# A change to a kernel

A Trainium2 kernel in raw Bass. Each change is traced through the code before it is run; then its result is given, and at the end why.

## The inputs

From the reference program:

~~~python
kernel_name = 'mk_xattn_seq_d1_seqx_r4_95ed9b'
~~~

The reference program's inputs, by name, type and shape:

~~~text
x: float32 [4, 512, 512]
ctx_2048: float32 [4, 512, 512]
mask_BxS2_bf1: bool [4, 512]
L0_xattn_ln1_w: float32 [512]
L0_xattn_ln1_b: float32 [512]
L0_xattn_q_w: float32 [512, 512]
L0_xattn_q_b: float32 [512]
L0_xattn_k_w: float32 [512, 512]
L0_xattn_k_b: float32 [512]
L0_xattn_v_w: float32 [512, 512]
L0_xattn_v_b: float32 [512]
L0_xattn_cproj_w: float32 [512, 512]
L0_xattn_cproj_b: float32 [512]
L0_xattn_ln2_w: float32 [512]
L0_xattn_ln2_b: float32 [512]
L0_xattn_fc_w: float32 [512, 2048]
L0_xattn_fc_b: float32 [2048]
L0_xattn_proj_w: float32 [2048, 512]
L0_xattn_proj_b: float32 [512]
~~~

## The kernel

This version passes the check below. Parts that the changes do not touch are left out, as marked.

~~~python
import concourse.bass as bass
from concourse import mybir
from contextlib import ExitStack
def cross_attention_block(nc: bass.Bass, x, ctxT, mask, vecs, q_w, k_w, v_w, c_w, c_b, fc_w, pj_w, pj_b, out):
    F32 = mybir.dt.float32
    R = mybir.dt.float32r
    U8 = mybir.dt.uint8
    ALU = mybir.AluOpType
    ACT = mybir.ActivationFunctionType
    AX = mybir.AxisListType
    B = 4
    SCALE = 1.0 / float(32 ** 0.5)
    EPS = 1e-5
    NS = 16
    NF = 16
    NI = 4 * NS
    NJ = B * NF
    ctx = ExitStack()
    with ctx:
        def sb(name, shape, dt):
            return ctx.enter_context(nc.sbuf_tensor(name, shape, dt))
        BIG = sb("BIG", [128, 24576], R)
        with nc.sbuf_tensor("WK", [128, 8192], R) as WK:
            pass
        with nc.sbuf_tensor("Pt", [128, 6, 2, 512], F32) as Pt, nc.sbuf_tensor("HN", [128, 4, 512], F32) as HN:
            pass
        SLX = sb("SLX", [128, 8192], R)
        with nc.sbuf_tensor("RAWY", [128, 2, 4, 512], F32) as RAWY:
            pass
        YT0 = sb("YT0", [128, 2, 4, 512], R)
        with nc.sbuf_tensor("V", [128, 16, 512], F32) as V:
            pass
        RW = sb("RW", [128, 2, 1024], F32)
        YT1 = sb("YT1", [128, 2, 4, 512], R)
        HR = sb("HR", [128, 2, 2, 512], R)
        R0 = sb("R0", [128, 4, 512], F32)
        R1 = sb("R1", [128, 4, 512], F32)
        R2 = sb("R2", [128, 4, 512], F32)
        FU = sb("FU", [128, 2, 512], F32)
        ident = sb("ident", [128, 128], F32)
        ones = sb("ones", [128, 32], F32)
        cbt = sb("cbt", [128, 512], F32)
        cols = sb("cols", [128, 28 + NF], F32)
# ... lines 44 to 49 left out
        mh = sb("mh", [128, 4], F32)
        mx = sb("mx", [128, 2, 16], F32)
        rc = sb("rc", [128, 16], F32)
        mT = sb("mT", [16, 128], R)
        def part(base, off, k):
            return base[:, off:off + 2048].rearrange("p (k n) -> p k n", k=k)
        WV = [part(BIG, i * 2048, 4) for i in range(2)]
        WKQ = [part(WK, i * 2048, 4) for i in range(4)]
        CT = [[part(BIG, 4096 + (2 * i + s) * 2048, 4) for s in range(2)] for i in range(2)]
        XT = [[part(BIG, 12288 + (2 * i + s) * 2048, 4) for s in range(2)] for i in range(2)]
        QK = [BIG[:, 20480 + i * 1024:20480 + (i + 1) * 1024].rearrange("p (s n) -> p s n", s=2) for i in range(4)]
        WC = [part(BIG, 20480 + i * 2048, 4) for i in range(2)]
        STK = [[part(BIG, 4096 * i + s * 2048, 4) for s in range(2)] for i in (1, 3, 2)]
        AT = [part(BIG, 16384 + s * 2048, 4) for s in range(2)]
        YT = [YT0, YT1]
        LN = [HN, R0, R0, R0]
        PLACE = [(BIG, 0), (BIG, 1), (BIG, 6), (BIG, 7), (BIG, 4), (BIG, 5), (SLX, 0), (SLX, 1), (BIG, 2), (BIG, 3),
                 (SLX, 2), (BIG, 8), (BIG, 9), (BIG, 10), (BIG, 11), (SLX, 3)]
        def slab(f):
            base, n = PLACE[f]
            return [base[:, 2048 * n + i * 512:2048 * n + (i + 1) * 512] for i in range(4)]
        ps = [ctx.enter_context(nc.psum_tensor(f"ps{i}", [128, 2, 512], F32)) for i in range(4)]
        def bank(i):
            return ps[i // 2][:, i % 2, :]
        qs = nc.dram_tensor("qs", (NS, 2, 4, 32, 512), F32, kind="Internal").ap()
        ks = nc.dram_tensor("ks", (NS, 2, 4, 32, 512), F32, kind="Internal").ap()
        hd = nc.dram_tensor("hd", (16, 128, 512), F32, kind="Internal").ap()
        mk = nc.dram_tensor("mk", (B, 512), F32, kind="Internal").ap()
        on = nc.dram_tensor("on", (1, 512), F32, kind="Internal").ap()
        xv = x.rearrange("b (c p) n -> b p c n", p=128)
        cv = ctxT.rearrange("b (k p) n -> b p k n", p=128)
        ov = out.rearrange("b (c p) n -> (b c) p n", p=128)
        def kp(w):
            return w.rearrange("(k p) n -> p k n", p=128)
        raw = [RAWY[:, 0], RAWY[:, 1], R0[:, :, :], R1[:, :, :]]
        RAW_X = [(3, 0), (2, 1), (0, 2), (2, 2)]
        RAW_C = [(1, 0), (1, 1), (3, 1), (1, 2)]
        S = {}
        for name in ("cst",
                     "p_pj", "p_tr", "p_ra", "p_rb", "p_pv", "p_sm", "p_cp", "p_ym", "p_fc", "p_pr",
                     "a_hi", "a_v", "a_qh", "a_xh", "a_ra", "a_pv", "a_ab", "a_ah", "a_wc", "a_g",
                     "v_hi", "v_lo", "v_bn", "v_ag", "v_ve", "v_nm", "v_mf", "v_fu", "v_ql", "v_rb", "v_t1", "v_rc",
                     "v_t2", "v_at", "v_wc", "v_ac", "v_sh", "v_sl", "v_hh", "v_hl", "v_o", "v_cp",
                     "g_rs", "g_lo", "g_xl", "g_ac", "g_al", "g_xc", "g_sl", "g_hb",
                     "d_vec", "d_m8", "d_mk", "d_on", "d_cb", "d_pb", "d_wc", "d_m"):
            S[name] = ctx.enter_context(nc.semaphore("s_" + name))
        for name, n in (("d_st", 3), ("d_qk", 4), ("d_xr", 4), ("d_hd", 4), ("d_h", 4), ("d_hb", 4), ("d_o", 4), ("d_w", 2)):
            for i in range(n):
                S[f"{name}{i}"] = ctx.enter_context(nc.semaphore(f"s_{name}{i}"))
        for i, parts in enumerate((4, 4, 2, 2)):
            for h in range(parts):
                S[f"d_raw{i}{h}"] = ctx.enter_context(nc.semaphore(f"s_d_raw{i}{h}"))
        class Lane:
            def __init__(self, eng):
                self.eng = eng
                self.met = {}
            def wait_ge(self, name, n):
                if self.met.get(name, 0) < n:
                    self.eng.wait_ge(S[name], n)
                    self.met[name] = n
        def evicted(u):
            b, n = divmod(u, 12)
            return ("a_v", 4 * b + n + 1) if n < 4 else ("v_ql", 8 * b + n - 3)
        def proj_bank(u):
            return 4 + (u + 1) % 4 if u < 44 else 6 + (u + 1) % 2
        def plan_maxima():
            rows, done, due = [], 24, []
            for s in range(NS):
                for kc in range(4):
                    for _ in range(4):
                        tile = None
                        if done < 16 * NS and (done < 16 * (s + 2) or kc >= 2):
                            tile = done
                            done += 1
# ... lines 124 to 129 left out
                        rows.append((tile, turn))
            return rows
        MAXIMA = plan_maxima()
        def plan_rings():
            a, b = {("mt", 0): 0}, {("s1", n): n for n in range(24)}
            for i in range(NI):
# ... lines 136 to 145 left out
                if i in (40, 44, 48, 52):
                    b[("yt", (i - 40) // 4)] = len(b)
            return a, b
        RA, RB = plan_rings()
        NA, NB = len(RA), len(RB)
        def added(i, hp):
            m = i // 2
            if hp and m >= 27:
                return "v_ac", m - 26
            return "g_ac", 2 * m + hp + 1 if m < 27 else m + 28
        def lows(f):
            return ("v_sl", 2 * f - 2) if 2 <= f < 5 else ("g_sl", 2 * f + 2 if f < 2 else 2 * f - 4)
        def stacked(s):
            return 32 + 112 * (s // 3 + 1)
        def last_s2(s):
            return RA[("s2", 4 * s + 3, 3)] + 1
        SLABS = (52, 53, 56, 59)
        block = ctx.enter_context(nc.Block())
        @block.sync
        def _(eng):
            sp = Lane(eng)
            def load_raw(i, src, parts):
                m = 4 // parts
                for h in range(parts):
                    eng.dma_start(raw[i][:, m * h:m * h + m, :], src[:, m * h:m * h + m, :]).then_inc(S[f"d_raw{i}{h}"], 16)
            def store_qk(b, g, which):
                kq = 8 * b + g + (4 if which else 0)
                n = kq % 4
                scr = (ks, qs)[which]
                for h, done in ((0, "a_qh"), (1, "v_ql")):
                    sp.wait_ge(done, kq + 1)
                    eng.dma_start(scr[4 * b + g, h].rearrange("j d t -> (j d) t"),
                                  QK[n][:, h, :].bitcast(F32)).then_inc(S[f"d_qk{n}"], 16)
# ... lines 179 to 183 left out
                    sp.wait_ge("p_pj", (32, 36, 44)[s])
                    sp.wait_ge("d_on", 16)
                    for row in (qd[96:97], kd[97:98]):
                        eng.dma_start(row, on.rearrange("(o a) t -> o a t", a=1).broadcast_to([1, 4, 512])).then_inc(sem, 16)
                else:
                    sp.wait_ge("p_ra", last_s2(s - 3))
                sp.wait_ge(f"d_qk{s % 4}", 32 * (2 * (s // 4) + 2))
                sp.wait_ge("d_mk", 16)
                for r, h in ((0, 0), (32, 1), (64, 0)):
                    eng.dma_start(qd[r:r + 32], qs[s, h].rearrange("j d t -> d j t")).then_inc(sem, 16)
                for r, h in ((0, 0), (32, 0), (64, 1)):
                    eng.dma_start(kd[r:r + 32], ks[s, h].rearrange("j d t -> d j t")).then_inc(sem, 16)
                eng.dma_start(kd[96:97], mk[s // 4:s // 4 + 1].rearrange(
                    "o (a t) -> o a t", a=1).broadcast_to([1, 4, 512])).then_inc(sem, 16)
            def store_max(q):
                sp.wait_ge("a_ra", RA[("mt", q)] + 1)
                eng.dma_start(STK[q % 3][0].bitcast(F32)[97:98, :, :], mT[:, :].bitcast(F32)).then_inc(S["d_m"], 16)
            def load_slab(f):
                n = f % 2
                if f < 2:
                    sp.wait_ge("p_pv", 48)
                else:
                    sp.wait_ge(*lows(f - 2))
                eng.dma_start(RW[:, n, 0:512].rearrange("p (k n) -> p k n", k=4),
                              kp(fc_w)[:, :, f * 128:(f + 1) * 128]).then_inc(S[f"d_w{n}"], 16)
                eng.dma_start(RW[:, n, 512:1024], pj_w[f * 128:(f + 1) * 128, :]).then_inc(S[f"d_w{n}"], 16)
            def ln2_load(b):
                if b == 0:
                    sp.wait_ge("p_pj", 48)
                elif b == 1:
                    sp.wait_ge("p_sm", 2 * NS)
                else:
                    sp.wait_ge("p_ym", 4 * (b - 1))
                for c in range(4):
                    sp.wait_ge(f"d_hd{c}", 16 * (b + 1))
                    eng.dma_start(LN[b][:, c, :], hd[4 * b + c]).then_inc(S[f"d_h{c}"], 16)
            for h in range(4):
                eng.dma_start(raw[0][:, h:h + 1, :], kp(v_w)[:, h:h + 1, :]).then_inc(S[f"d_raw0{h}"], 16)
                eng.dma_start(raw[1][:, h:h + 1, :], cv[0][:, h:h + 1, :]).then_inc(S[f"d_raw1{h}"], 16)
            load_raw(2, kp(k_w), 2)
            load_raw(3, xv[0], 2)
            sp.wait_ge("v_lo", 7)
            load_raw(0, kp(q_w), 2)
# ... lines 227 to 231 left out
            sp.wait_ge("cst", 3)
            eng.dma_start(on.rearrange("a (p c) -> (a p) c", c=32), ones[0:16, :]).then_inc(S["d_on"], 16)
            eng.dma_start(cbt[:, :], c_b.partition_broadcast(128)).then_inc(S["d_cb"], 16)
            sp.wait_ge("v_lo", 9)
# ... lines 236 to 262 left out
            eng.dma_start(R2[:, :, :], kp(c_w)).then_inc(S["d_wc"], 16)
            for i in range(NI):
                s, kc = divmod(i, 4)
                b = i // 16
                if kc == 0 and s >= 1 and s + 2 < NS:
                    load_stack(s + 2)
                for m in range(4):
# ... lines 270 to 320 left out
        def _(eng):
            pe = Lane(eng)
            def mm3(outp, a, b, first, last):
                eng.matmul(outp, a[0], b[0], start=first, stop=False)
                eng.matmul(outp, a[1], b[0], start=False, stop=False)
                return eng.matmul(outp, a[0], b[1], start=False, stop=last)
            def proj_V(b, cs):
                for h in range(4 if b == 0 else 2):
# ... lines 329 to 336 left out
                    for c in cs:
# ... lines 338 to 343 left out
                        if k == 3:
                            ins.then_inc(S["p_pj"], 1)
            def proj_T(b, g, which):
                u = 12 * b + (8 if which else 4) + g
                wt = WKQ[2 * which:2 * which + 2]
                acts = XT[b % 2] if which else CT[b % 2]
                for h in range(2):
                    if which:
                        pe.wait_ge("v_hi", 5)
                        if h:
                            pe.wait_ge("a_hi", 7)
                        pe.wait_ge("g_lo", 2 + h)
                        pe.wait_ge("a_xh", 4 * b + 2 + 2 * h)
                        pe.wait_ge("g_xl", 4 * b + 2 + 2 * h)
                    else:
                        pe.wait_ge("a_hi", 5 + h)
                        if h:
                            pe.wait_ge("v_lo", 9)
                        else:
                            pe.wait_ge("g_lo", 1)
                    if h == 0:
                        if u >= 44:
                            pe.wait_ge(*evicted((42, 41, 44, 45)[u - 44]))
                        else:
                            pe.wait_ge(*evicted(u - 4))
                    for k in (2 * h, 2 * h + 1):
                        ins = mm3(bank(proj_bank(u)), [w[:, k, g * 128:(g + 1) * 128] for w in wt],
                                  [a[:, k, :] for a in acts], k == 0, k == 3)
                ins.then_inc(S["p_pj"], 1)
            def x_turn(b):
                pe.wait_ge("cst", 2)
                pe.wait_ge("v_nm", 4 * (b + 1))
                for k in range(4):
                    if b:
                        pe.wait_ge("v_fu", 4 * (b - 1) + k + 1)
                    for c in range(4):
                        ins = eng.transpose(bank(k)[:, c * 128:(c + 1) * 128],
                                            raw[RAW_X[b][0]][:, c, k * 128:(k + 1) * 128], ident[:, :])
                    ins.then_inc(S["p_tr"], 1)
            def ring_a(place):
                if place >= 3:
                    pe.wait_ge("a_ra", place - 2)
                elif place:
                    pe.wait_ge(*evicted(43))
                return bank(3 + place % 3)
            def ring_b(place):
                if place >= 3:
                    pe.wait_ge("v_rb", place - 2)
                else:
                    pe.wait_ge("v_fu", 13 + place)
                return bank(place % 3)
            def s1(tile):
                s, n = divmod(tile, 16)
                qc, j = divmod(n, 4)
                Q_, K_ = STK[s % 3]
                pe.wait_ge(f"d_st{s % 3}", stacked(s))
                bk = ring_b(RB[("s1", tile)])
                eng.matmul(bk, Q_[0:97, j, qc * 128:(qc + 1) * 128], K_[0:97, j, :],
                           start=True, stop=True).then_inc(S["p_rb"], 1)
            def turn_maxima(q):
                pe.wait_ge("cst", 2)
                pe.wait_ge("v_rb", RB[("s1", 16 * q + 15)] + 1)
                bk = ring_a(RA[("mt", q)])
                eng.transpose(bk[0:16, 0:128], mx[:, q % 2, :], ident[:, :]).then_inc(S["p_ra"], 1)
            def s2(i, j):
                s, kc = divmod(i, 4)
                Q_, K_ = STK[s % 3]
                pe.wait_ge(f"d_st{s % 3}", stacked(s))
                pe.wait_ge("d_m", 16 * (s + 1))
                bk = ring_a(RA[("s2", i, j)])
                eng.matmul(bk, K_[0:98, j, kc * 128:(kc + 1) * 128], Q_[0:98, j, :],
                           start=True, stop=True).then_inc(S["p_ra"], 1)
            def pv(i):
                s, kc = divmod(i, 4)
                b, g = divmod(s, 4)
                pe.wait_ge("a_ra", RA[("s2", i, 3)] + 1)
                pe.wait_ge("a_v", 4 * (b + 1))
                if kc == 0:
                    if s:
                        pe.wait_ge("a_pv", s)
                    else:
                        pe.wait_ge(*evicted(47))
                for j in range(4):
                    r = (2 * i + j // 2) % 6
                    c = (4 * g + j) * 32
                    ins = eng.matmul(bank(6)[32 * j:32 * j + 32, :], V[:, 4 * b + kc, c:c + 32], Pt[:, r, j % 2, :],
                                     start=kc == 0, stop=kc == 3)
                ins.then_inc(S["p_pv"], 1)
            def sums(s, kc):
                i = 4 * s + kc
                pe.wait_ge("cst", 3)
                pe.wait_ge(*added(i, 0))
                pe.wait_ge(*added(i, 1))
                if kc == 1:
                    if s:
                        pe.wait_ge("v_t1", s)
                    else:
                        pe.wait_ge(*evicted(46))
                for j in range(4):
                    ins = eng.matmul(bank(7)[32 * j:32 * j + 32, :], ones[:, :], R0[:, j, :], start=kc == 1, stop=kc == 3)
                ins.then_inc(S["p_sm"], 1)
            def cproj(b, c, outp):
                pe.wait_ge("v_wc", 4)
                pe.wait_ge("a_ah", 4 * b + 4)
                pe.wait_ge("g_al", 4 * b + 4)
                for k in range(4):
                    ins = mm3(outp, [a[:, k, c * 128:(c + 1) * 128] for a in AT], [w[:, k, :] for w in WC], k == 0, k == 3)
                return ins
            def y_turn(b, k, bk):
                for c in range(4):
                    ins = eng.transpose(bk[:, c * 128:(c + 1) * 128], LN[b][:, c, k * 128:(k + 1) * 128], ident[:, :])
                return ins
            def fc(i):
                b, f = divmod(i, NF)
                sl = slab(f)
                Y = YT[b % 2]
                pe.wait_ge(*lows(f))
                pe.wait_ge("a_xh", 20 + 4 * b)
                pe.wait_ge("g_xl", 20 + 4 * b)
                if i < 2:
                    pe.wait_ge("a_ra", NA)
                else:
                    pe.wait_ge("a_g", i - 1)
                for k in range(4):
                    ins = mm3(bank(4 + i % 2), [sl[h][:, k * 128:(k + 1) * 128] for h in range(2)],
                              [Y[:, h, k, :] for h in range(2)], k == 0, k == 3)
                ins.then_inc(S["p_fc"], 1)
            def pj(i):
                b, f = divmod(i, NF)
                sl = slab(f)
                pe.wait_ge("v_hl", i + 1)
                for c in range(4):
                    if f == 0:
                        if b:
                            pe.wait_ge("v_o", 4 * (b - 1) + c + 1)
                        else:
                            pe.wait_ge("a_ra", NA)
                            pe.wait_ge("v_rb", NB)
                    mm3(bank(c), [HR[:, i % 2, h, c * 128:(c + 1) * 128] for h in range(2)], [sl[2], sl[3]],
                        f == 0, f == NF - 1).then_inc(S["p_pr"], 1)
            for b in range(B):
                if b == 0:
                    proj_V(0, range(4))
                elif b < 3:
                    proj_V(b, range(2))
                    proj_V(b, range(2, 4))
                else:
                    for c in range(4):
                        proj_V(b, [c])
                        s1(2 * c)
                        s1(2 * c + 1)
                for g in range(4):
                    if b == 0 and g == 2:
                        x_turn(0)
                    proj_T(b, g, 0)
                    if b == 3:
                        s1(8 + 2 * g)
                        s1(9 + 2 * g)
                if 0 < b < 3:
                    x_turn(b + 1)
                for g in range(4):
                    if b == 3 and g == 2:
                        turn_maxima(0)
                    proj_T(b, g, 1)
                    if b == 0 and g == 1:
                        x_turn(1)
                    if b == 3:
                        s1(16 + 2 * g)
                        s1(17 + 2 * g)
            for i in range(NI):
                s, kc = divmod(i, 4)
                b = i // 16
                s2(i, 0)
                s2(i, 1)
                for m in range(4):
                    if m >= 2:
                        s2(i, m)
                    tile, turn = MAXIMA[4 * i + m]
                    if tile is not None:
                        s1(tile)
                    if turn is not None:
                        turn_maxima(turn)
                    if m == 2 and kc == 1 and i >= 5:
                        sums(s - 1, 3)
                    if m == 2 and i >= 20 and 5 <= i % 16 < 9:
                        bk = ring_b(RB[("cp", b - 1, i % 16 - 5)])
                        cproj(b - 1, i % 16 - 5, bk).then_inc(S["p_rb"], 1)
                if kc == 3:
                    sums(s, 1)
                if i >= 1:
                    pv(i - 1)
                if i in (40, 44, 48, 52):
                    k = (i - 40) // 4
                    pe.wait_ge("v_nm", 20)
                    bk = ring_b(RB[("yt", k)])
                    y_turn(0, k, bk).then_inc(S["p_rb"], 1)
            pv(NI - 1)
            for i in range(NJ + 1):
                b, f = divmod(i, NF)
                if i < NJ:
                    fc(i)
                if i == 0:
                    sums(NS - 1, 3)
                if i >= 1:
                    pj(i - 1)
                if 2 <= i < 6:
                    if i < 4:
                        pe.wait_ge("a_pv", NS)
                        pe.wait_ge("v_t1", NS)
                    else:
                        pe.wait_ge("v_cp", i - 3)
                    cproj(3, i - 2, bank(6 + i % 2)).then_inc(S["p_cp"], 1)
                if i < NJ and b + 1 < B and 11 <= f < 15:
                    k = f - 11
                    pe.wait_ge("v_nm", 16 + 4 * (b + 1) + 4)
                    if b == 0 and k < 2:
                        pe.wait_ge("v_cp", 4 - k)
                    else:
                        pe.wait_ge("v_fu", 16 + 4 * b + k - 1)
                    y_turn(b + 1, k, bank(6 + f % 2)).then_inc(S["p_ym"], 1)
        @block.scalar
        def _(eng):
            act = Lane(eng)
            def split_ctx(b):
                i, n = RAW_C[b]
                if b >= 2:
                    act.wait_ge("p_pj", 12 * (b - 2) + 8)
                for h in range(2):
                    act.wait_ge(f"d_raw{i}{h}", 16 * (n + 1))
                    eng.activation(CT[b % 2][0][:, 2 * h:2 * h + 2, :], raw[i][:, 2 * h:2 * h + 2, :],
                                   ACT.Copy).then_inc(S["a_hi"], 1)
            def x_high(b):
                for k in range(4):
                    act.wait_ge("v_fu", 4 * b + k + 1)
                    eng.activation(XT[b % 2][0][:, k, :], R2[:, k, :], ACT.Copy).then_inc(S["a_xh"], 1)
            def qk_high(b, g, which):
                kq = 8 * b + 4 * which + g
                u = 12 * b + 4 + 4 * which + g
                n = kq % 4
                act.wait_ge("d_vec", 16)
                act.wait_ge("p_pj", u + 1)
                if kq >= 4:
                    act.wait_ge(f"d_qk{n}", 32 * (kq // 4))
                eng.activation(QK[n][:, 0, :], bank(proj_bank(u)), ACT.Identity,
                               bias=vec[:, 3 - which, g:g + 1]).then_inc(S["a_qh"], 1)
            def copy_maxima(q):
                place = RA[("mt", q)]
                act.wait_ge("p_ra", place + 1)
                if q:
                    act.wait_ge("d_m", 16 * q)
                eng.activation(mT[:, :], bank(3 + place % 3)[0:16, 0:128], ACT.Copy, scale=-1.0).then_inc(S["a_ra"], 1)
            def exp(i, j):
                r = (2 * i + j // 2) % 6
                place = RA[("s2", i, j)]
                act.wait_ge("p_ra", place + 1)
                if i < 3:
                    act.wait_ge("p_pj", 48)
                else:
                    act.wait_ge("p_pv", i - 2)
                    act.wait_ge(*added(i - 3, j // 2))
                eng.activation(Pt[:, r, j % 2, :], bank(3 + place % 3), ACT.Exp, scale=SCALE).then_inc(S["a_ra"], 1)
            def split_out(s):
                b, g = divmod(s, 4)
                ta = R1[:, 3, :]
                act.wait_ge("v_at", s + 1)
                eng.activation(ta, ta, ACT.Identity, bias=vec[:, 4, g:g + 1]).then_inc(S["a_ab"], 1)
                act.wait_ge("a_ab", s + 1)
                if g == 0:
                    if b:
                        act.wait_ge("p_rb", RB[("cp", b - 1, 3)] + 1)
                    else:
                        act.wait_ge("p_pj", 48)
                eng.activation(AT[0][:, g, :], ta, ACT.Copy).then_inc(S["a_ah"], 1)
            def copy_pv(s):
                act.wait_ge("p_pv", 4 * s + 4)
                if s:
                    act.wait_ge("v_at", s)
                else:
                    act.wait_ge("g_lo", 7)
                eng.activation(R1[:, 0, :], bank(6), ACT.Copy).then_inc(S["a_pv"], 1)
            def gelu(i):
                b, f = divmod(i, NF)
                n = i % 2
                g = HN[:, n, :] if i < 12 else R1[:, n, :]
                act.wait_ge("p_fc", i + 1)
                if i < 2:
                    act.wait_ge("p_rb", RB[("yt", 3)] + 1)
                elif i in (12, 13):
                    act.wait_ge("v_at", NS)
                else:
                    act.wait_ge("v_hl", i - 1)
                eng.activation(g, bank(4 + i % 2), ACT.Gelu_apprx_tanh, bias=fcb[:, f:f + 1]).then_inc(S["a_g"], 1)
            eng.dma_start(cols[:, :], vecs).then_inc(S["d_vec"], 16)
            for h in range(4):
                act.wait_ge(f"d_raw1{h}", 16)
                eng.activation(CT[0][0][:, h:h + 1, :], raw[1][:, h:h + 1, :], ACT.Copy).then_inc(S["a_hi"], 1)
            for h in range(2):
                act.wait_ge(f"d_raw2{h}", 16)
                eng.activation(WKQ[0][:, 2 * h:2 * h + 2, :], raw[2][:, 2 * h:2 * h + 2, :], ACT.Copy).then_inc(S["a_hi"], 1)
            act.wait_ge("d_raw01", 32)
            eng.activation(WKQ[2][:, 2:4, :], raw[0][:, 2:4, :], ACT.Copy).then_inc(S["a_hi"], 1)
            for b in range(B):
                for c in range(4):
                    act.wait_ge("p_pj", 12 * b + c + 1)
                    eng.activation(V[:, 4 * b + c, :], bank(proj_bank(12 * b + c)), ACT.Copy).then_inc(S["a_v"], 1)
                for g in range(4):
                    if b == 0 and g == 2:
                        x_high(0)
                    qk_high(b, g, 0)
                if b < 3:
                    split_ctx(b + 1)
                    if b:
                        x_high(b + 1)
                for g in range(4):
                    if b == 3 and g == 2:
                        copy_maxima(0)
                    qk_high(b, g, 1)
                    if b == 0 and g == 1:
                        x_high(1)
            for i in range(NI):
                s, kc = divmod(i, 4)
                exp(i, 0)
                exp(i, 1)
                for m in range(4):
                    if m >= 2:
                        exp(i, m)
                    turn = MAXIMA[4 * i + m][1]
                    if turn is not None:
                        copy_maxima(turn)
                if i >= 5 and kc == 3 and (s - 1) % 4:
                    split_out(s - 1)
                if i >= 5 and kc == 0 and (s - 2) % 4 == 0:
                    split_out(s - 2)
                if i >= 1 and (i - 1) % 4 == 3:
                    copy_pv((i - 1) // 4)
                if i in (40, 44, 48, 52):
                    k = (i - 40) // 4
                    act.wait_ge("v_rb", RB[("yt", k)] + 1)
                    eng.activation(YT0[:, 0, k, :], FU[:, k % 2, :], ACT.Copy).then_inc(S["a_xh"], 1)
# ... lines 683 to 688 left out
            for i in range(NJ):
# ... lines 690 to 693 left out
                if b + 1 < B and 11 <= f < 15:
                    k = f - 11
                    act.wait_ge("v_fu", 16 + 4 * b + k + 1)
                    if k == 0 and b:
                        act.wait_ge("p_fc", 16 * b)
                    elif k == 0:
                        act.wait_ge("p_pv", NI)
                    eng.activation(YT[(b + 1) % 2][:, 0, k, :], FU[:, k % 2, :], ACT.Copy).then_inc(S["a_xh"], 1)
        @block.vector
        def _(eng):
            dve = Lane(eng)
            def statistics(src, slot, n, c):
                eng.bn_stats(st[:, c, :], src[:, c, :]).then_inc(S["v_bn"], 1)
            def variances(slot, n):
                dve.wait_ge("v_bn", 4 * n + 4)
                for c in range(4):
                    eng.bn_aggr(mv[:, slot, c, :], st[:, c, :]).then_inc(S["v_ag"], 1)
                dve.wait_ge("v_ag", 4 * n + 4)
                eng.tensor_scalar(ve[:, slot, :], mv[:, slot, :, 1], EPS, None, ALU.add).then_inc(S["v_ve"], 1)
            def norm(src, slot, n, c):
                dve.wait_ge("g_rs", n + 1)
                eng.tensor_scalar(src[:, c, :], src[:, c, :], mv[:, slot, c, 0:1], rs[:, slot, c:c + 1],
                                  ALU.subtract, ALU.mult).then_inc(S["v_nm"], 1)
            def x_norm(b):
                i, n = RAW_X[b]
                for c in range(4):
                    dve.wait_ge(f"d_raw{i}{c // 2}", 16 * (n + 1))
                    statistics(raw[i], b % 2, b, c)
                variances(b % 2, b)
                for c in range(4):
                    norm(raw[i], b % 2, b, c)
            def x_affine(b):
                dve.wait_ge("d_vec", 16)
                if b == 0:
                    dve.wait_ge("d_mk", 16)
                if b >= 2:
                    dve.wait_ge("p_pj", 12 * (b - 2) + 12)
                for k in range(4):
                    dve.wait_ge("p_tr", 4 * b + k + 1)
                    if b:
                        dve.wait_ge("g_xl", 4 * (b - 1) + k + 1)
                    eng.tensor_scalar(R2[:, k, :], bank(k), vec[:, 0, k:k + 1], vec[:, 1, k:k + 1],
                                      ALU.mult, ALU.add).then_inc(S["v_fu"], 1)
            def qk_low(b, g, which):
                kq = 8 * b + 4 * which + g
                u = 12 * b + 4 + 4 * which + g
                dve.wait_ge("d_vec", 16)
                dve.wait_ge("a_qh", kq + 1)
                eng.scalar_tensor_tensor(
                    out=QK[kq % 4][:, 1, :], in0=bank(proj_bank(u)), scalar=vec[:, 3 - which, g:g + 1],
                    in1=QK[kq % 4][:, 0, :].bitcast(F32), op0=ALU.add, op1=ALU.subtract).then_inc(S["v_ql"], 1)
            def maximum(tile):
                s, n = divmod(tile, 16)
                qc, j = divmod(n, 4)
                place = RB[("s1", tile)]
                dve.wait_ge("p_rb", place + 1)
                if s >= 2:
                    dve.wait_ge("p_ra", RA[("mt", s - 2)] + 1)
                eng.tensor_reduce(mx[:, s % 2, 4 * j + qc:4 * j + qc + 1], bank(place % 3),
                                  AX.X, ALU.max).then_inc(S["v_rb"], 1)
            def divide_a(s):
                dve.wait_ge("p_sm", 2 * s + 2)
                eng.transpose(R1[:, 1, :], bank(7)).then_inc(S["v_t1"], 1)
            def divide_b(s):
                dve.wait_ge("v_t1", s + 1)
                eng.reciprocal(rc[:, :], R1[:, 1, 0:512:32]).then_inc(S["v_rc"], 1)
                dve.wait_ge("v_rc", s + 1)
                eng.transpose(R1[:, 2, :].rearrange("p (a b) -> p a b", b=32),
                              rc[:, :].rearrange("p (a o) -> p a o", o=1).broadcast_to([128, 16, 32])).then_inc(S["v_t2"], 1)
            def divide_c(s):
                dve.wait_ge("v_t2", s + 1)
                dve.wait_ge("a_pv", s + 1)
                if s:
                    dve.wait_ge("g_al", s)
                eng.tensor_tensor(R1[:, 3, :], R1[:, 0, :], R1[:, 2, :], ALU.mult).then_inc(S["v_at"], 1)
            def split_slab(f):
# ... lines 770 to 772 left out
                if f < 2:
                    dve.wait_ge("p_pj", 48)
                elif f < 4:
                    dve.wait_ge("p_ra", last_s2(13))
                elif f < 6:
                    dve.wait_ge("p_ra", NA)
                else:
                    dve.wait_ge("p_pv", NI)
                    dve.wait_ge(*added(NI - 1, 0))
                    dve.wait_ge(*added(NI - 1, 1))
                if 11 <= f < 15:
                    dve.wait_ge("p_cp", 4)
                if f == 15:
                    dve.wait_ge("v_hl", 12)
                for h in range(2):
                    eng.tensor_copy(sl[2 * h], RW[:, n, 512 * h:512 * h + 512]).then_inc(S["v_sh"], 1)
                    if 2 <= f < 5:
                        dve.wait_ge("v_sh", 2 * f + h + 1)
                        eng.tensor_tensor(sl[2 * h + 1], RW[:, n, 512 * h:512 * h + 512], sl[2 * h].bitcast(F32),
                                          ALU.subtract).then_inc(S["v_sl"], 1)
            for h in range(4):
# ... lines 794 to 811 left out
            eng.tensor_scalar(mf, mf, 2.0 ** 127, None, ALU.mult).then_inc(S["v_mf"], 1)
            dve.wait_ge("d_raw00", 32)
            eng.tensor_copy(WKQ[2][:, 0:2, :], raw[0][:, 0:2, :]).then_inc(S["v_hi"], 1)
            for b in range(B):
                if b == 3:
                    for tile in range(8):
                        maximum(tile)
                if 0 < b < 3:
                    x_norm(b + 1)
                for g in range(4):
                    if b == 0 and g == 2:
                        x_affine(0)
                        x_norm(1)
                    qk_low(b, g, 0)
                    if b == 3:
                        maximum(8 + 2 * g)
                        maximum(9 + 2 * g)
                if 0 < b < 3:
                    x_affine(b + 1)
                for g in range(4):
                    qk_low(b, g, 1)
                    if b == 0 and g == 1:
                        x_affine(1)
                    if b == 3:
                        maximum(16 + 2 * g)
                        maximum(17 + 2 * g)
            for i in range(NI):
                s, kc = divmod(i, 4)
                b = i // 16
                for m in range(4):
                    tile = MAXIMA[4 * i + m][0]
                    if tile is not None:
                        maximum(tile)
                    if m == 1 and i >= 5 and kc == 2:
                        divide_a(s - 1)
                    if m == 1 and i >= 5 and kc == 3:
                        divide_c(s - 1)
                    if m == 2 and i >= 20 and 5 <= i % 16 < 9:
                        c = i % 16 - 5
                        place = RB[("cp", b - 1, c)]
                        dve.wait_ge("p_rb", place + 1)
                        dve.wait_ge("g_xc", 4 * (b - 1) + c + 1)
                        eng.tensor_tensor(R2[:, c, :], bank(place % 3), R2[:, c, :], ALU.add).then_inc(S["v_rb"], 1)
                if i >= 5 and kc == 2:
                    divide_b(s - 1)
                if i >= 54 and kc % 2:
                    r = (2 * i + 1) % 6
                    dve.wait_ge("a_ra", RA[("s2", i, 3)] + 1)
                    dve.wait_ge("p_sm", i // 2)
                    eng.tensor_tensor(R0[:, 2:4, :], Pt[:, (r - 2) % 6, :, :], Pt[:, r, :, :], ALU.add).then_inc(S["v_ac"], 1)
                if i in (40, 44, 48, 52):
                    k = (i - 40) // 4
                    place = RB[("yt", k)]
                    dve.wait_ge("p_rb", place + 1)
                    if k >= 2:
                        dve.wait_ge("g_xl", 16 + k - 1)
                    eng.tensor_scalar(FU[:, k % 2, :], bank(place % 3), vec[:, 5, k:k + 1], vec[:, 6, k:k + 1],
                                      ALU.mult, ALU.add).then_inc(S["v_rb"], 1)
                if 1 <= i <= 4:
                    dve.wait_ge("a_wc", i)
                    eng.tensor_tensor(WC[1][:, i - 1, :], R2[:, i - 1, :], WC[0][:, i - 1, :].bitcast(F32),
                                      ALU.subtract).then_inc(S["v_wc"], 1)
                if 26 <= i < 30:
                    dve.wait_ge(f"d_h{i - 26}", 16)
                    statistics(HN, 0, 4, i - 26)
                if i == 30:
                    variances(0, 4)
                if 31 <= i < 39 and i % 2:
                    norm(HN, 0, 4, (i - 31) // 2)
                if i in SLABS:
                    split_slab(SLABS.index(i))
            split_slab(4)
            split_slab(5)
            for i in range(NJ + 1):
                b, f = divmod(i, NF)
                if i < NJ:
# ... lines 888 to 890 left out
                    if i < 2:
                        dve.wait_ge("p_pv", NI)
                    else:
                        dve.wait_ge("p_pr", 4 * (i - 1))
# ... lines 895 to 901 left out
                if i >= 1 and f == 0:
                    for c in range(4):
                        dve.wait_ge("p_pr", 4 * (i - 1) + c + 1)
                        dve.wait_ge("g_hb", 4 * (b - 1) + c + 1)
                        eng.tensor_tensor(R2[:, c, :], bank(c), R2[:, c, :], ALU.add).then_inc(S["v_o"], 1)
                if 2 <= i < 6:
                    c = i - 2
                    dve.wait_ge("p_cp", c + 1)
                    dve.wait_ge("g_xc", 12 + c + 1)
                    eng.tensor_tensor(R2[:, c, :], bank(6 + i % 2), R2[:, c, :], ALU.add).then_inc(S["v_cp"], 1)
                if 1 <= i < 10:
                    split_slab(i + 5)
                if i == 13:
                    split_slab(15)
                if i < NJ and b + 1 < B:
                    if 3 <= f < 7:
                        dve.wait_ge(f"d_h{f - 3}", 16 * (b + 2))
                        statistics(R0, (b + 1) % 2, 5 + b, f - 3)
                    if f == 6:
                        variances((b + 1) % 2, 5 + b)
                    if 7 <= f < 11:
                        norm(R0, (b + 1) % 2, 5 + b, f - 7)
                    if 11 <= f < 15:
                        k = f - 11
                        dve.wait_ge("p_ym", 4 * b + k + 1)
                        dve.wait_ge("g_xl", 16 + 4 * b + k + 3)
                        eng.tensor_scalar(FU[:, k % 2, :], bank(6 + f % 2), vec[:, 5, k:k + 1], vec[:, 6, k:k + 1],
                                          ALU.mult, ALU.add).then_inc(S["v_fu"], 1)
        @block.gpsimd
        def _(eng):
            pool = Lane(eng)
            def low(dst, src, high, name):
                eng.tensor_tensor(dst, src, high.bitcast(F32), ALU.subtract).then_inc(S[name], 1)
            def root(slot, n):
                pool.wait_ge("cst", 4)
                pool.wait_ge("v_ve", n + 1)
                eng.tensor_tensor(rs[:, slot, :], ve[:, slot, :], mh[:, :], ALU.pow).then_inc(S["g_rs"], 1)
            def x_low(b):
                for k in range(4):
                    pool.wait_ge("a_xh", 4 * b + k + 1)
                    low(XT[b % 2][1][:, k, :], R2[:, k, :], XT[b % 2][0][:, k, :], "g_xl")
            def ctx_low(b):
                i = RAW_C[b][0]
                for h in range(2):
                    pool.wait_ge("a_hi", 6 + 2 * b + h)
                    low(CT[b % 2][1][:, 2 * h:2 * h + 2, :], raw[i][:, 2 * h:2 * h + 2, :],
                        CT[b % 2][0][:, 2 * h:2 * h + 2, :], "g_lo")
            def out_low(s):
                pool.wait_ge("a_ah", s + 1)
                low(AT[1][:, s % 4, :], R1[:, 3, :], AT[0][:, s % 4, :], "g_al")
            def y_low(b, k):
                pool.wait_ge("a_xh", 16 + 4 * b + k + 1)
                low(YT[b % 2][:, 1, k, :], FU[:, k % 2, :], YT[b % 2][:, 0, k, :], "g_xl")
            def slab_low(f):
                sl = slab(f)
                for h in range(2):
                    pool.wait_ge("v_sh", 2 * f + h + 1)
                    low(sl[2 * h + 1], RW[:, f % 2, 512 * h:512 * h + 512], sl[2 * h], "g_sl")
            eng.memset(ident[:, :], 0.0).then_inc(S["cst"], 1)
            pool.wait_ge("cst", 1)
            eng.affine_select(out=ident[:, :], in_=ident[:, :], compare_op=ALU.not_equal, fill=1.0, base=0,
                              pattern=[[-1, 128]], channel_multiplier=1).then_inc(S["cst"], 1)
            eng.memset(ones[:, :], 1.0).then_inc(S["cst"], 1)
            eng.memset(mh[:, :], -0.5).then_inc(S["cst"], 1)
            pool.wait_ge("a_hi", 5)
            low(WKQ[1][:, 0:2, :], raw[2][:, 0:2, :], WKQ[0][:, 0:2, :], "g_lo")
            root(0, 0)
            pool.wait_ge("v_hi", 5)
            low(WKQ[3][:, 0:2, :], raw[0][:, 0:2, :], WKQ[2][:, 0:2, :], "g_lo")
            pool.wait_ge("a_hi", 7)
            low(WKQ[3][:, 2:4, :], raw[0][:, 2:4, :], WKQ[2][:, 2:4, :], "g_lo")
            x_low(0)
            root(1, 1)
            ctx_low(1)
            x_low(1)
            for b in (2, 3):
                root(b % 2, b)
                ctx_low(b)
                x_low(b)
            for i in range(NI):
                s, kc = divmod(i, 4)
                b = i // 16
                if kc % 2:
                    for hp in range(2 if i < 54 else 1):
                        r = (2 * i + hp) % 6
                        pool.wait_ge("a_ra", RA[("s2", i, 2 * hp + 1)] + 1)
                        if i == 1:
                            pool.wait_ge("p_tr", 16)
                        else:
                            pool.wait_ge("p_sm", i // 2)
                        eng.tensor_tensor(R0[:, 2 * hp:2 * hp + 2, :], Pt[:, (r - 2) % 6, :, :], Pt[:, r, :, :],
                                          ALU.add).then_inc(S["g_ac"], 1)
                if i >= 5 and kc == 3 and (s - 1) % 4:
                    out_low(s - 1)
                if i >= 5 and kc == 0 and (s - 2) % 4 == 0:
                    out_low(s - 2)
                if i in (40, 44, 48, 52):
                    y_low(0, (i - 40) // 4)
                if 10 <= i % 16 < 14:
                    c = i % 16 - 10
                    pool.wait_ge("d_cb", 16)
                    pool.wait_ge(f"d_xr{c}", 16 * (b + 1))
                    eng.tensor_tensor(R2[:, c, :], R2[:, c, :], cbt[:, :], ALU.add).then_inc(S["g_xc"], 1)
                if i == 30:
                    root(0, 4)
                if i in SLABS[:2]:
                    slab_low(SLABS.index(i))
            slab_low(5)
            for i in range(NJ):
                b, f = divmod(i, NF)
                if i == 0:
                    out_low(NS - 1)
# ... lines 1014 to 1017 left out
                if f == (8 if b == 0 else 3):
                    for c in range(4):
                        pool.wait_ge("d_pb", 16)
                        pool.wait_ge(f"d_hb{c}", 16 * (b + 1))
                        eng.tensor_tensor(R2[:, c, :], R2[:, c, :], cbt[:, :], ALU.add).then_inc(S["g_hb"], 1)
                if b + 1 < B:
                    if f == 6:
# ... lines 1025 to 1027 left out
_PRE = "L0_xattn_"
_COLS = ["ln1_w", "ln1_b", "q_b", "k_b", "v_b", "ln2_w", "ln2_b", "fc_b"]
_REST = ["q_w", "k_w", "v_w", "cproj_w", "cproj_b", "fc_w", "proj_w", "proj_b"]
def kernel(**inputs):
# ... lines 1032 to 1043 left out
    for n, a in data.items():
        a = _np.ascontiguousarray(a)
        arrays[f"in_{n}"] = a
        args.append(nc.dram_tensor(f"in_{n}", a.shape, _mybir.dt.from_np(a.dtype), kind="ExternalInput").ap())
    args.append(nc.dram_tensor("out_0", (4, 512, 512), _mybir.dt.float32, kind="ExternalOutput").ap())
    cross_attention_block(nc, *args)
    r = _run(nc, [arrays], core_ids=[0])
    return r.results[0]["out_0"]
~~~

## The check

Each version is built for the chip and then run in the instruction-level simulator with its race detector on. The run must end, and the outputs must be finite and agree with the reference within bounds. A version can fail by a data race, a semaphore race, a deadlock, NaN or inf, wrong values, a read of memory that it has not written, or a refusal by the build. The simulator fills memory that was never written with NaN and refuses most reads of bytes that still belong to an earlier tile. The race detector takes semaphore waits and drains, with what follows from them, as order. Queue order serves between TensorE's matmuls and transposes, except in the row-tile case below; on another engine it does not order a compute instruction's write after an earlier compute instruction's read, whatever the distance. It also counts as data races, when nothing orders them, two engines on one PSUM bank and 32-partition quadrant, reads included; two matmuls from different row tiles of one tiling mode into one bank and quadrant; and two Pool instructions in which different Q7 cores both read or both write the same 16 partitions, the cores being counted from each operand's start partition. A wait on an engine's compute instruction covers its earlier compute instructions. Most reads of SBUF or PSUM bytes last written under another tensor's name are refused, padding included.

## Change 1, to the kernel above

~~~diff
--- before.py
+++ after.py
@@ -68,6 +68,13 @@
         def slab(f):
             base, n = PLACE[f]
             return [base[:, 2048 * n + i * 512:2048 * n + (i + 1) * 512] for i in range(4)]
+        SECOND = RW.rearrange("p a (h t) -> p (a h) t", h=2)
+        def pair(m):
+            if m % 2 == 0 or m > 21:
+                return R0[:, :, :]
+            return RAWY[:, 0] if m <= 17 else SECOND
+        def pair_before(m):
+            return m - 1 if m < 23 else m
         ps = [ctx.enter_context(nc.psum_tensor(f"ps{i}", [128, 2, 512], F32)) for i in range(4)]
         def bank(i):
             return ps[i // 2][:, i % 2, :]
@@ -202,6 +209,7 @@
                 n = f % 2
                 if f < 2:
                     sp.wait_ge("p_pv", 48)
+                    sp.wait_ge("p_sm", 22)
                 else:
                     sp.wait_ge(*lows(f - 2))
                 eng.dma_start(RW[:, n, 0:512].rearrange("p (k n) -> p k n", k=4),
@@ -440,8 +448,13 @@
                     else:
                         pe.wait_ge(*evicted(46))
                 for j in range(4):
-                    ins = eng.matmul(bank(7)[32 * j:32 * j + 32, :], ones[:, :], R0[:, j, :], start=kc == 1, stop=kc == 3)
+                    ins = eng.matmul(bank(7)[32 * j:32 * j + 32, :], ones[:, :], pair(i // 2)[:, j, :], start=kc == 1, stop=kc == 3)
                 ins.then_inc(S["p_sm"], 1)
+            def columns(i):
+                if i >= 4:
+                    sums((i - 4) // 4, (i - 4) % 4 + 1)
+                pv(i - 2)
+                pv(i - 1)
             def cproj(b, c, outp):
                 pe.wait_ge("v_wc", 4)
                 pe.wait_ge("a_ah", 4 * b + 4)
@@ -505,7 +518,7 @@
                     if b == 3 and g == 2:
                         turn_maxima(0)
                     proj_T(b, g, 1)
-                    if b == 0 and g == 1:
+                    if b == 0 and g == 3:
                         x_turn(1)
                     if b == 3:
                         s1(16 + 2 * g)
@@ -516,6 +529,8 @@
                 s2(i, 0)
                 s2(i, 1)
                 for m in range(4):
+                    if m == 2 and i >= 2 and i % 2 == 0:
+                        columns(i)
                     if m >= 2:
                         s2(i, m)
                     tile, turn = MAXIMA[4 * i + m]
@@ -523,21 +538,15 @@
                         s1(tile)
                     if turn is not None:
                         turn_maxima(turn)
-                    if m == 2 and kc == 1 and i >= 5:
-                        sums(s - 1, 3)
                     if m == 2 and i >= 20 and 5 <= i % 16 < 9:
                         bk = ring_b(RB[("cp", b - 1, i % 16 - 5)])
                         cproj(b - 1, i % 16 - 5, bk).then_inc(S["p_rb"], 1)
-                if kc == 3:
-                    sums(s, 1)
-                if i >= 1:
-                    pv(i - 1)
                 if i in (40, 44, 48, 52):
                     k = (i - 40) // 4
                     pe.wait_ge("v_nm", 20)
                     bk = ring_b(RB[("yt", k)])
                     y_turn(0, k, bk).then_inc(S["p_rb"], 1)
-            pv(NI - 1)
+            columns(NI)
             for i in range(NJ + 1):
                 b, f = divmod(i, NF)
                 if i < NJ:
@@ -658,7 +667,7 @@
                     if b == 3 and g == 2:
                         copy_maxima(0)
                     qk_high(b, g, 1)
-                    if b == 0 and g == 1:
+                    if b == 0 and g == 3:
                         x_high(1)
             for i in range(NI):
                 s, kc = divmod(i, 4)
@@ -830,7 +839,7 @@
                     x_affine(b + 1)
                 for g in range(4):
                     qk_low(b, g, 1)
-                    if b == 0 and g == 1:
+                    if b == 0 and g == 3:
                         x_affine(1)
                     if b == 3:
                         maximum(16 + 2 * g)
@@ -842,7 +851,7 @@
                     tile = MAXIMA[4 * i + m][0]
                     if tile is not None:
                         maximum(tile)
-                    if m == 1 and i >= 5 and kc == 2:
+                    if m == 2 and i >= 5 and kc == 2:
                         divide_a(s - 1)
                     if m == 1 and i >= 5 and kc == 3:
                         divide_c(s - 1)
@@ -857,8 +866,8 @@
                 if i >= 54 and kc % 2:
                     r = (2 * i + 1) % 6
                     dve.wait_ge("a_ra", RA[("s2", i, 3)] + 1)
-                    dve.wait_ge("p_sm", i // 2)
-                    eng.tensor_tensor(R0[:, 2:4, :], Pt[:, (r - 2) % 6, :, :], Pt[:, r, :, :], ALU.add).then_inc(S["v_ac"], 1)
+                    dve.wait_ge("p_sm", pair_before(i // 2))
+                    eng.tensor_tensor(pair(i // 2)[:, 2:4, :], Pt[:, (r - 2) % 6, :, :], Pt[:, r, :, :], ALU.add).then_inc(S["v_ac"], 1)
                 if i in (40, 44, 48, 52):
                     k = (i - 40) // 4
                     place = RB[("yt", k)]
@@ -987,9 +996,9 @@
                         pool.wait_ge("a_ra", RA[("s2", i, 2 * hp + 1)] + 1)
                         if i == 1:
                             pool.wait_ge("p_tr", 16)
-                        else:
-                            pool.wait_ge("p_sm", i // 2)
-                        eng.tensor_tensor(R0[:, 2 * hp:2 * hp + 2, :], Pt[:, (r - 2) % 6, :, :], Pt[:, r, :, :],
+                        elif i >= 5:
+                            pool.wait_ge("p_sm", pair_before(i // 2))
+                        eng.tensor_tensor(pair(i // 2)[:, 2 * hp:2 * hp + 2, :], Pt[:, (r - 2) % 6, :, :], Pt[:, r, :, :],
                                           ALU.add).then_inc(S["g_ac"], 1)
                 if i >= 5 and kc == 3 and (s - 1) % 4:
                     out_low(s - 1)
~~~

### Trace

1. Hunks in order.
- `SECOND`, `pair`, `pair_before`: the pair sums of exponentials alternate between R0 (m even or m > 21), RAWY[:, 0] (odd m ≤ 17) and an RW view (m = 19, 21).
- `load_slab`: adds `p_sm` 22 for f < 2.
- `sums` reads `pair(i // 2)`. `columns(i)` holds one sums and two pv.
- `x_turn(1)`, `x_high(1)`, `x_affine(1)` move from g == 1 to g == 3.
- PE main loop: `columns(i)` at m == 2 of even i ≥ 2, and `columns(NI)` at the end; the old sums and pv calls go.
- `divide_a` moves from m == 1 to m == 2.
- DVE and Pool adds write `pair(m)` and wait `p_sm` ≥ `pair_before(m)`; Pool at i = 3 loses its `p_sm` wait.

2. Storage. RAWY shares bytes with YT0, so RAWY[:, 0] equals YT0[:, 0]. V (32 KiB) is overlaid by RW (8 KiB), YT1 (16 KiB) and HR (8 KiB), so RW equals V rows 0 to 3, which are batch 0. No tensor is allocated. `RW.rearrange("p a (h t) -> p (a h) t", h=2)` merges strides 1024 and 512 into four runs of 512. Both views are fp32 in SBUF, legal for the Pool and DVE writes and as a moving operand beside fp32 `ones`. Shapes [128, 2, 512] and [128, 512] match.

3. Order of sums. `sums((i - 4) // 4, (i - 4) % 4 + 1)` gives (0,1) at i=4, (0,3) at i=6, (1,1) at i=8. So columns(i) sums m = (i-4)/2. columns(62) gives m = 29, columns(64) gives m = 30, and the retained `sums(NS - 1, 3)` gives m = 31. That is 32 increments in order. pv: columns(2) gives 0 and 1, columns(64) gives 62 and 63, so 64 increments in order.

4. Is each pair buffer free when rewritten? Up to m = 22 the previous user is m-2, and `p_sm` ≥ m-1 means sums 0 to m-2 are done. At m=2 that is 1; at m=21, 20; at m=22 (R0 after m=20), 21. At m=23 R0 was used by m=22, and `pair_before` returns 23. From there on it returns m. DVE's half at m = 27 to 31 uses the same function. Closed.

5. First write of RAWY[:, 0], Pool i = 3, which now has no `p_sm` wait. Earlier users of raw[0] are v_w, q_w and x of batch 2, read last by `x_turn(2)`. Pool waited `p_tr` 16 at i=1, which covers x_turn(2) and x_turn(3), and through them the DVE norm writes. The same wait covers R0, holding x of batch 3.

6. Last read of RAWY[:, 0] is sums m=17 in columns(38). ACT first writes YT0[:, 0, 0] at i=40 after `v_rb` of ("yt", 0). DVE made that after `p_rb` of y_turn(0), issued on PE at the end of i=40. The wait covers sums 17, and Pool's write through `added`. fc later reads bytes written under YT0. Closed.

7. First write of RW is m=19, Pool i=39, after `p_sm` 18. Sums 17 sits in columns(38), behind pv(15) of columns(16), the last reader of V rows 0 to 3. Later pv reads rows 4 and up. The slab DMA needs sums 21, in columns(46); `p_sm` 22 says so, and `p_pv` 48 comes from pv(47) in columns(48), so the added wait creates no cycle.

8. Does moving pv stall exp? exp(i) needs `p_pv` i-2, that is pv(i-3). For i=5 that is pv(2), in columns(4); for i=6 it is pv(3), also in columns(4). Both precede the s2 calls that feed the next ring turn. pv(i-1) in columns(i) needs exp(i-1, 3), whose s2 was issued in i-1. Before columns, PE only issues s2(i,0), s2(i,1) and two s1, needing ring places three back.

9. Tight tail. Pool and DVE at i=55 (m=27) wait `p_sm` 27, sums 26, in columns(56). That sums needs added m=26, made at i=53 after sums 25 in columns(54). PE's two s1 before columns(56) need maxima that DVE does before its blocked add. exp(55) needs m=26 and pv(52); exp(56,0) and (56,1) need m=26 and pv(53), in columns(54). The cp matmuls at i=53 to 56 are evicted by DVE before its add. The last: m=31 at i=63 needs sums 30 in columns(64), which needs only added m=30. No cycle.

10. Banks 6 and 7. pv(4s) in columns(4s+2) waits `a_pv` s, made at the end of ACT's iteration 4s from `p_pv` 4s, reached in columns(4s). sums(s,1) in columns(4s+4) waits `v_t1` s from DVE iteration 4s+2. divide_a(s-1) there waits `p_sm` 2s, from columns(4s+2). DVE does maximum of the m=2 tile first, whose s1 is issued after columns; columns needs no later DVE step. First uses keep `evicted(46)` and `evicted(47)`.

11. R1 scratch: divide_b(s) overwrites R1[:, 2] read by divide_c(s-1). Is the read ordered? PE's s2(4s+6, 1) precedes columns(4s+6) and waits exps of iteration 4s+5, after ACT's split_out(s-1), which waited `v_at` s. `p_sm` 2s+2 carries that order to DVE. `v_rc` orders R1[:, 1], and `v_t2` orders rc.

12. Moved x_turn(1). Banks 0 to 3 wait `v_fu` 1 to 4; projections up to u=11 use banks 4 to 7. `v_nm` 8 comes in DVE's q half... correction: which = 0 is the key half, at g=2, still earlier. x_affine(1) waits `p_tr` and `g_xl`; x_high(1) waits `v_fu`; counts keep their order. `p_tr` 8 now follows proj_T(0,3,1), needing `v_ql` 4, which needs no QK store. The loads that refill R0 are in left-out sync lines, so whether they wait on `p_tr` cannot be read.

13. Weighing. The riskiest new access is the RAWY[:, 0] pair under YT0, closed by `act.wait_ge("v_rb", RB[("yt", k)] + 1)`; next is RW over V, closed by `p_sm` 18 behind pv(15). The tail waits are acyclic. The remaining doubt is the unseen reload of R0 against the later x_turn(1). The forecast is that the version passes.

Verdict before the run: it passes the check (chance of passing: 83 in 100).

### Result

The version passed the check. It also gave the right result on a Trainium2 chip.

## Why change 1 passed

A near version failed with a data race:

~~~text
RaceCondition: Single-core race (core 0)
READ(V) without proper synchronization with prior op WRITE(RW) which is Pool instruction #42, but this READ is only synchronized with Pool instructions through #40.
Prior Instruction I-7699 :  PL TensorTensor wait:S[s_a_ra]>=18 out=[dt.float32@RW_set+1024:[[2048, 128], [1, 1024]]] in=[dt.float32@Pt_set+5120:[[6144, 128], [1, 1024]], dt.float32@Pt_set+1024:[[6144, 128], [1, 1024]]] op=AluOpType.add  update:S[s_g_ac]++1
[cut]
~~~

From that version to this one:

~~~diff
--- before.py
+++ after.py
@@ -69,7 +69,9 @@
             base, n = PLACE[f]
             return [base[:, 2048 * n + i * 512:2048 * n + (i + 1) * 512] for i in range(4)]
-        PAIR = [R0[:, :, :], RW.rearrange("p a (h t) -> p (a h) t", h=2)]
+        SECOND = RW.rearrange("p a (h t) -> p (a h) t", h=2)
         def pair(m):
-            return PAIR[m % 2 if m < 22 else 0]
+            if m % 2 == 0 or m > 21:
+                return R0[:, :, :]
+            return RAWY[:, 0] if m <= 17 else SECOND
         def pair_before(m):
             return m - 1 if m < 23 else m
~~~

The easiest place to break is the storage of the second pair buffer. `RW` is 8 KiB per partition and lies over `V` rows 0 to 3, which are batch 0 and which pv(0) to pv(15) read.

The near version had `return PAIR[m % 2 if m < 22 else 0]`, so every odd m from 1 to 21 wrote `RW`. Its message names a Pool add into `RW` at +1024 that waits only for `s_a_ra` >= 18, and a READ(V) not ordered after it. For hp = 1 the threshold is at least 4i + 5, so 18 fits i = 3 (m = 1) but not i = 5. In the printed code only pv reads `V`, and `RW` at +1024 lies over `V` rows 2 and 3, so the reader is a batch 0 pv.

Here `return RAWY[:, 0] if m <= 17 else SECOND` keeps odd m up to 17 off `V`. m = 19 starts at i = 39 after `p_sm` 18. Sums 17 is in columns(38), after pv(15) in columns(16).

`RAWY[:, 0]` is free at its first pair write, Pool's i = 3: Pool's `pool.wait_ge("p_tr", 16)` covers the last transposes of raw[0]. ACT first writes `YT0` after the "yt" wait, behind sums 17. `sp.wait_ge("p_sm", 22)` states that the slab load comes after sums 21; `p_pv` 48, from columns(48), already covers it.

The rule, from the check and the message: when two engines access shared bytes under two names and one of them writes, the accesses need an order from semaphore waits or drains, with what follows from them.

The trace in hindsight. The forecast was right. Step 7 decided it, with steps 5 and 6 for the other buffer; their counts hold. Step 9 has two false phrases. It says that columns(64) "needs only added m=30", but sums(15, 1) there also waits `v_t1` 15, from divide_a(14) in DVE's i = 62, before the add of i = 63, so no cycle follows. The other is "The cp matmuls at i=53 to 56 are evicted by DVE before its add". The one at i = 56 is evicted after the add of i = 55; it is issued after columns(56), so no cycle follows. Step 9's account of the s1 tiles, and step 8's ring places, rest on the partly left-out plans. The pass settles, for the simulator, step 12's doubt about the unseen reload of R0 against the later x_turn(1); the chip run gave the right result.

To carry over. When a change gives a scratch buffer a second use over bytes shared with another tensor, find the last read under the old name and the first write under the new one, and count the semaphore value that joins them at each switch of buffer.
